# A change to a kernel

A Trainium2 kernel in raw Bass. Each change is traced through the code before it is run; then its result is given, and at the end why.

## The inputs

The reference program's inputs, by name, type and shape:

~~~text
x: float32 [128, 384, 14, 14]
L0_conv_qw: float32 [256, 384]
L0_conv_qb: float32 [256]
L0_conv_q_s: float32 [256]
L0_conv_q_t: float32 [256]
L0_conv_kw: float32 [256, 384]
L0_conv_kb: float32 [256]
L0_conv_k_s: float32 [256]
L0_conv_k_t: float32 [256]
L0_conv_vw: float32 [1024, 384]
L0_conv_vb: float32 [1024]
L0_conv_v_s: float32 [1024]
L0_conv_v_t: float32 [1024]
L0_conv_lvw: float32 [1024, 3, 3]
L0_conv_lvb: float32 [1024]
L0_conv_lv_s: float32 [1024]
L0_conv_lv_t: float32 [1024]
L0_conv_th1w: float32 [8, 8]
L0_conv_th1b: float32 [8]
L0_conv_th2w: float32 [8, 8]
L0_conv_th2b: float32 [8]
L0_conv_ab: float32 [8, 196]
L0_conv_pw: float32 [384, 1024]
L0_conv_pb: float32 [384]
L0_conv_p_s: float32 [384]
L0_conv_p_t: float32 [384]
~~~

## The kernel

This version passes the check below. Parts that the changes do not touch are left out, as marked.

~~~python
import numpy as np
import concourse.bass as bass
from concourse import mybir
from contextlib import ExitStack
BATCH, DIM, RES = 128, 384, 14
PIX = RES * RES
NH, KD, D = 8, 32, 128
DH = NH * D
GROUPS, GC = 32, DIM // 32
P = 128
PAIRS = BATCH // 2
CT = DIM // P
QT = NH * KD // P
VT = DH // P
COLS = 2 * PIX
HP = NH * RES
PITCH = RES + 1
HALF = RES // 2 * PITCH
ROWS = 112
BLK = 32
BLOCKS = 7
QUADS = P // BLK
PART = VT * BLK
TURNED = 2 * BLOCKS * PART
WIDE, REST = 8 * RES, 6 * RES
SCORES = NH * PIX
HR = P // KD
VPAD = 32 * PITCH
ACC_ROWS = 2 * RES + 1
IMG = (RES + 1) * RES
ACC = ACC_ROWS * RES
WINDOW = (2 * RES - 1) * RES
BANK = 512
TAPS = [k for k in range(9) if k != 4]
SCALE = KD ** -0.5
EPS = 1e-5
RUN = CT * PIX
SUM_SCALE, SQUARE_SCALE = 2.0 ** -10, 2.0 ** -5
NPAR = 3 * 12 + 3 * CT + 3 * VT + 9 * VT
def build(nc, A, out):
    f32, f32r = mybir.dt.float32, mybir.dt.float32r
    ALU, ACT = mybir.AluOpType, mybir.ActivationFunctionType
    MUL, ADD, SUB = ALU.mult, ALU.add, ALU.subtract
    with ExitStack() as ctx:
        def sb(name, shape, dt=f32):
            return ctx.enter_context(nc.sbuf_tensor(name, shape, dt))
        def over(name, shape, skip=0):
            with nc.sbuf_tensor(f"{name}_skip", [P, max(skip, 1)], f32) if skip else ExitStack():
                with nc.sbuf_tensor(name, shape, f32r) as tensor:
                    return tensor
        def sem(name):
            return ctx.enter_context(nc.semaphore(name))
# ... lines 53 to 77 left out
        qa = sb("qa", [P, 4 * RES * HP])
# ... lines 79 to 84 left out
        o_hi = sb("o_hi", [P, VT, COLS], f32r)
        o_lo = over("o_lo", [P, VT, COLS])
        stage_wp = sb("stage_wp", [P, VT * COLS])
        shared = sb("shared", [P, VT * ACC + 4 * DH + CT * COLS])
        psA = ctx.enter_context(nc.psum_tensor("psA", [P, 2, BANK], f32))
        psL = ctx.enter_context(nc.psum_tensor("psL", [P, 2, BANK], f32))
        psM = ctx.enter_context(nc.psum_tensor("psM", [P, 2, BANK], f32))
        psC = ctx.enter_context(nc.psum_tensor("psC", [P, 2, BANK], f32))
        vt_at, res_at = VT * ACC, VT * ACC + 4 * DH
        acc = shared[:, 0:vt_at].rearrange("p (c n) -> p c n", c=VT)
        vt = shared[:, vt_at:vt_at + 4 * DH].rearrange("p (i j n) -> p i j n", i=2, j=2)
        res = shared[:, res_at:].rearrange("p (i k n) -> p i k n", i=2, k=CT)
        abx = shared[0:HP, vt_at:vt_at + WINDOW]
        heads_at = VT // 2 * ACC
        by_head = shared[0:HP, heads_at:heads_at + 2 * RES * PIX].rearrange("p (i n) -> p i n", i=2)
        q, k = [qk_room[:, n * QT * COLS:(n + 1) * QT * COLS].rearrange("p (k n) -> p k n", k=QT) for n in range(2)]
        unused = qk_room[:, 4 * COLS:].rearrange("p (s n) -> p s n", s=2)
        scores = qa[0:WIDE, :].rearrange("p (i c h n) -> p i c h n", i=2, c=2, h=NH)
        turned = qa[:, 0:TURNED].rearrange("p (i b c n) -> p i b c n", i=2, b=BLOCKS, c=VT)
        raw = [v.rearrange("p (j n) -> p j n", j=2) for v in (qa[:, TURNED:TURNED + 2 * DH], qk_room[:, 0:2 * DH])]
        by_key = nc.dram_tensor("by_key", (2, BLOCKS * BLK, DH), f32, kind="Internal").ap()
        attn = qa[0:HALF, :].rearrange("p (i j g n) -> p i j g n", i=2, j=2, g=NH)
        stage_w = qa[:, 0:CT * 12 * P].rearrange("p (k m) -> p k m", k=CT)
        stage_p = stage_wp[:, 0:VT * DIM].rearrange("p (k m) -> p k m", k=VT)
        at = [0]
        def part(n, groups):
            v = par[:, at[0]:at[0] + n * groups]
            at[0] += n * groups
            return v.rearrange("p (a c) -> p a c", a=groups) if groups > 1 else v
        qkv_b, qkv_s, qkv_t = part(12, 1), part(12, 1), part(12, 1)
        p_b, p_s, p_t = part(CT, 1), part(CT, 1), part(CT, 1)
# ... lines 116 to 125 left out
        s_x, s_res = sem("s_x"), sem("s_res")
        s_store = sem("s_store")
        s_kron1, s_kron2, s_c = sem("s_kron1"), sem("s_kron2"), sem("s_c")
        s_whi, s_wlo, s_wphi, s_wplo = sem("s_whi"), sem("s_wlo"), sem("s_wphi"), sem("s_wplo")
        s_ones, s_zero, s_biasmm = sem("s_ones"), sem("s_zero"), sem("s_biasmm")
        s_ready = sem("s_ready")
        s_v_mm, s_qk_mm, s_proj_mm = sem("s_v_mm"), sem("s_qk_mm"), sem("s_proj_mm")
        s_logit_mm, s_turned = sem("s_logit_mm"), sem("s_turned")
        s_mix_mm, s_av_mm = sem("s_mix_mm"), sem("s_av_mm")
        s_gsum_mm = sem("s_gsum_mm")
        s_v_sb, s_conv0, s_qk_sb, s_exp = sem("s_v_sb"), sem("s_conv0"), sem("s_qk_sb"), sem("s_exp")
        s_xhi, s_mix_sb, s_relu = sem("s_xhi"), sem("s_mix_sb"), sem("s_relu")
        s_conv, s_score, s_rinv = sem("s_conv"), sem("s_score"), sem("s_rinv")
        s_pout, s_out, s_add, s_olo = sem("s_pout"), sem("s_out"), sem("s_add"), sem("s_olo")
        s_bst, s_mv, s_msq, s_stat = sem("s_bst"), sem("s_mv"), sem("s_msq"), sem("s_stat")
        s_gs, s_gmsq, s_gvar = sem("s_gs"), sem("s_gmsq"), sem("s_gvar")
        s_gsub, s_xn = sem("s_gsub"), sem("s_xn")
        s_score_mm, s_score_a, s_score_v = sem("s_score_mm"), sem("s_score_a"), sem("s_score_v")
        s_moved = [sem(f"s_moved{u}") for u in range(4)]
        s_vt_out, s_vt_sb, s_ones_in = [sem("s_vt_out0"), sem("s_vt_out1")], [sem("s_vt_sb0"), sem("s_vt_sb1")], sem("s_ones_in")
        s_raw = [sem("s_raw0"), sem("s_raw1")]
        s_eps, s_bias, s_rstd, s_xlo, s_mixw = sem("s_eps"), sem("s_bias"), sem("s_rstd"), sem("s_xlo"), sem("s_mixw")
        W_PARTS = [slice(4 * P, 8 * P), slice(0, 4 * P), slice(8 * P, 12 * P)]
        block = ctx.enter_context(nc.Block())
        OUTS = 16 * QUADS
        MOVES = 16 * NH
        N_PAR_DMA = 5
        def keys(img, b):
            return probs[0:HP, img, b, :].rearrange("p (r w) -> p r w", w=PITCH)[:, :, 0:RES]
        def group(b):
            return b // 4
        def score_bank(r):
            return (psL if r < 2 else psM)[:, r % 2, 0:2 * PIX]
        def score_rows(c):
            return WIDE if c == 0 else REST
        UNITS = [(img, c) for img in range(2) for c in range(2)]
        USES = [(img, n) for img in range(2) for n in range(7)]
        def logit_bank(n):
            return (psL if n % 4 < 2 else psM)[0:HP, n % 2, :]
        def mix_bank(use):
            return (psM if use % 4 < 2 else psL)[0:HALF, use % 2, :]
        def t_has_next(t):
            return not isinstance(t, int) or t < PAIRS - 1
        def wait_alone(eng, semaphore, value):
            eng.wait_ge(semaphore, value)
            eng.nop(nofuse=True)
        def rounds(eng, step):
            step(0, True, False)
            with eng.Fori(1, PAIRS - 1) as t:
                step(t, False, False)
            step(PAIRS - 1, False, True)
        @block.sync
        def _(sp):
            def load_x(t):
                sp.dma_start(xs[:, :, :, :].rearrange("p i k n -> p i (k n)"), x_pairs[t]).then_inc(s_x, 16)
            load_x(0)
            sp.dma_start(same[:, :], A["same"]).then_inc(s_gconst, 16)
            w_rows = A["wqkv"].rearrange("(p k) m -> p k m", p=P)
            for n, cols in enumerate(W_PARTS):
                sp.dma_start(stage_w[:, :, cols], w_rows[:, :, cols]).then_inc(s_w[n], 16)
            for dst, src in ((par[:, :], A["par"]), (small[:, :], A["small"]),
                             (abx[:, :], A["abx"]),
                             (mixw[HP:HP + 1, 0, :, :], A["th2b"]), (mixw[HP:HP + 1, 1, :, :], A["th2b"])):
                sp.dma_start(dst, src).then_inc(s_par, 16)
            sp.dma_start(probs[HP:HP + 1, :, :, :].rearrange("p i b n -> p (i b n)"), A["ones"]).then_inc(s_ones_in, 16)
            sp.dma_start(stage_p, A["wp"].rearrange("(k p) m -> p k m", p=P)).then_inc(s_wp, 16)
            def residual(t):
                sp.dma_start(res.rearrange("p i k n -> p i (k n)"), x_pairs[t - 1]).then_inc(s_res, 16)
            def store(t):
                sp.wait_ge(s_out, 3 * t)
                sp.dma_start(o_pairs[t - 1], res.rearrange("p i k n -> p i (k n)")).then_inc(s_store, 16)
                sp.wait_ge(s_store, 16 * t)
            def turned_out(t, img):
                sp.wait_ge(s_turned, 2 * t + img + 1)
                for a in range(QUADS):
                    sp.dma_start(by_key[img].rearrange("(b r) (a n) -> r a b n", r=BLK, a=QUADS)[:, a, :, :],
                                 turned[a * BLK:(a + 1) * BLK, img, :, :, :].rearrange("p b c n -> p b (c n)")
                                 ).then_inc(s_vt_out[img], 16)
            def moves(t, u):
                img, c = UNITS[u]
                sp.wait_ge(s_score_a, 8 * t + 2 * u + 2)
                sp.wait_ge(s_score_v, 8 * t + 2 * u + 2)
                lo, hi = c * WIDE // RES, (c * WIDE + score_rows(c)) // RES
                for h in range(NH):
                    sp.dma_start(by_head[lo * NH + h:(hi - 1) * NH + h + 1:NH, img, :].rearrange("w (b j) -> w b j", b=RES),
                                 scores[0:score_rows(c), img, c, h, :]).then_inc(s_moved[u], 16)
            def keys_in(t, img):
                if img == 0:
                    sp.wait_ge(s_moved[2], MOVES * (t + 1))
                    wait_alone(sp, s_moved[3], MOVES * (t + 1))
                sp.wait_ge(s_vt_out[img], OUTS * (t + 1))
                for jc in range(2):
                    sp.dma_start(raw[img][0:ROWS, jc, :],
                                 by_key[img, jc * HALF:jc * HALF + ROWS, :]).then_inc(s_raw[img], 16)
            def step(t, first, last):
                if not last:
                    sp.wait_ge(s_xhi, t + 1)
                    sp.wait_ge(s_xlo, t + 1)
                    load_x(t + 1)
                if first:
                    sp.wait_ge(s_bias, 1)
                else:
                    sp.wait_ge(s_olo, 8 * t)
                    wait_alone(sp, s_av_mm, 8 * t)
                for u in range(4):
                    moves(t, u)
                turned_out(t, 0)
                turned_out(t, 1)
                keys_in(t, 0)
                keys_in(t, 1)
                if not first:
                    store(t)
                residual(t + 1)
            rounds(sp, step)
            for m in range(CT):
                sp.wait_ge(s_out, 3 * (PAIRS - 1) + m + 1)
                sp.dma_start(o_tiles[PAIRS - 1, m], res[:, :, m, :]).then_inc(s_store, 16)
            sp.wait_ge(s_store, 16 * (PAIRS - 1 + CT))
        @block.tensor
        def _(pe):
            def split3(dst, wlo, whi, rlo, rhi, begin, end):
                for n, (w, r) in enumerate(((wlo, rhi), (whi, rlo), (whi, rhi))):
                    last = nc.tensor.matmul(dst, w, r, start=(begin and n == 0), stop=(end and n == 2))
                return last
            def qkv_tile(m, n):
                for c in range(CT):
                    col = slice(n * P, (n + 1) * P)
                    last = split3(psA[:, m % 2, 0:COLS], w_lo[:, c, col], w_hi[:, c, col],
                                  x_lo[:, :, c, :], x_hi[:, :, c, :], c == 0, c == CT - 1)
                return last
            def group_sums(p):
                nc.tensor.matmul(psA[:, 1, 0:4], same[:, :], mv[:, :, :].rearrange("p i s -> p (i s)"),
                                 start=True, stop=True).then_inc(s_gsum_mm, 1)
            def project(t, m, whole):
                if m == 0:
                    pe.wait_ge(s_v_sb, VT * t + VT - 1) if whole else pe.wait_ge(s_add, 8 * t - 1)
                elif m == 1:
                    pe.wait_ge(s_v_sb, VT * t + VT) if whole else pe.wait_ge(s_add, 8 * t)
                else:
                    pe.wait_ge(s_pout, 3 * (t - 1) + 1)
                for c in range(VT):
                    if m == 0 and c % 2 == 0:
                        pe.wait_ge(s_olo, 8 * (t - 1) + 2 + c)
                    col = slice(m * P, (m + 1) * P)
                    last = split3(psA[:, m % 2, 0:COLS], wp_lo[:, c, col], wp_hi[:, c, col],
                                  o_lo[:, c, :], o_hi[:, c, :], c == 0, c == VT - 1)
                last.then_inc(s_proj_mm, 1)
            pe.wait_ge(s_gconst, 16)
            pe.wait_ge(s_mv, 3)
            group_sums(0)
            def bias_table():
                pe.wait_ge(s_kron1, 1)
                nc.tensor.matmul(psC[0:HP, 0, 0:WINDOW], kron1[:, :, :].rearrange("p g i -> p (g i)"), abx[:, :],
                                 start=True, stop=True).then_inc(s_biasmm, 1)
            def head_scores(t, first, u):
                img, c = UNITS[u]
                if u:
                    pe.wait_ge(s_score_a, 8 * t + 2 * u)
                    pe.wait_ge(s_score_v, 8 * t + 2 * u)
                else:
                    pe.wait_ge(s_qk_sb, 4 * t + 4)
                    if not first:
                        pe.wait_ge(s_mix_sb, 14 * t)
                at_ = img * PIX + c * WIDE
                for kt in range(QT):
                    for r in range(QUADS):
                        part_ = slice(r * KD, (r + 1) * KD)
                        mm = nc.tensor.matmul(score_bank(r)[0:score_rows(c), kt * PIX:(kt + 1) * PIX],
                                              q[part_, kt, at_:at_ + score_rows(c)],
                                              k[part_, kt, img * PIX:(img + 1) * PIX], start=True, stop=True)
                mm.then_inc(s_score_mm, 1)
            def step(t, first, last):
                if first:
                    pe.wait_ge(s_wlo, 1)
                pe.wait_ge(s_xhi, t + 1)
                pe.wait_ge(s_xlo, t + 1)
                for m in range(2):
                    if not first:
# ... lines 304 to 325 left out
                if first:
                    pe.wait_ge(s_v_sb, VT)
                for n in range(RES):
                    img, b0 = n // 7, 2 * (n % 7)
                    if n == 0:
                        pe.wait_ge(s_score_a, 8 * t + 8)
                        pe.wait_ge(s_score_v, 8 * t + 8)
                    if n % 7 == 0:
                        pe.wait_ge(s_moved[2 * img], MOVES * (t + 1))
                        pe.wait_ge(s_moved[2 * img + 1], MOVES * (t + 1))
                    if n >= 4:
                        pe.wait_ge(s_score, 28 * t + 2 * n - 6)
                    nc.tensor.matmul(logit_bank(n)[:, 0:2 * PIX], kron1[:, :, :].rearrange("p g i -> p (g i)"),
                                     by_head[:, img, b0 * PIX:(b0 + 2) * PIX], start=True, stop=True
                                     ).then_inc(s_logit_mm, 1)
                    if n == 2 and not last:
                        pe.wait_ge(s_v_sb, VT * (t + 1))
                        pe.wait_ge(s_stat, 4 * (t + 1))
                        group_sums(t + 1)
# ... lines 345 to 350 left out
                for use, (img, n) in enumerate(USES):
# ... lines 352 to 358 left out
                    for jc in range(2):
                        for b in range(2):
                            mm = nc.tensor.matmul(bank[:, jc, :, b, :],
                                                  probs[0:HP + 1, img, 2 * n + b, jc * HALF:(jc + 1) * HALF],
                                                  mixw[0:HP + 1, img, 2 * n + b, :].rearrange("p (g i) -> p g i", g=NH),
                                                  start=True, stop=True)
                    mm.then_inc(s_mix_mm, 1)
                if first:
                    pe.wait_ge(s_wplo, VT)
# ... lines 368 to 374 left out
                for u in range(8):
# ... lines 376 to 378 left out
                    for e in range(2):
                        g = 2 * n + e
                        for jc in range(2):
                            mm = nc.tensor.matmul(psA[:, u % 2, e * PIX:(e + 1) * PIX],
                                                  vt[0:HALF, img, jc, g * D:(g + 1) * D], attn[:, img, jc, g, :],
                                                  start=(jc == 0), stop=(jc == 1))
                    mm.then_inc(s_av_mm, 1)
            rounds(pe, step)
            for m in range(CT):
                project(PAIRS, m, False)
        @block.scalar
        def _(act):
            def x_high(p):
                act.wait_ge(s_xn, 2 * (p + 1))
                nc.scalar.copy(x_hi[:, :, :, :], xs[:, :, :, :]).then_inc(s_xhi, 1)
            def weights_high(n):
                act.wait_ge(s_w[n], 16)
                nc.scalar.copy(w_hi[:, :, W_PARTS[n]], stage_w[:, :, W_PARTS[n]]).then_inc(s_whi, 1)
            weights_high(0)
            weights_high(1)
            x_high(0)
            weights_high(2)
            def conv_centre(t, first, c):
                act.wait_ge(s_v_sb, VT * t + c + 1)
                if not first and c % 2 == 0:
                    act.wait_ge(s_olo, 8 * (t - 1) + c + 2)
                if c >= VT // 2:
                    act.wait_ge(s_logit_mm, 14 * t + c - 2)
                src = vpad[:, c, PITCH + 1:PITCH + 1 + ACC_ROWS * PITCH].rearrange("p (r w) -> p r w", w=PITCH)
                nc.scalar.activation(acc[:, c, :].rearrange("p (r w) -> p r w", w=RES), src[:, :, 0:RES],
                                     ACT.Identity, bias=l_t[:, c:c + 1], scale=taps[:, c, 4:5]).then_inc(s_conv0, 1)
            def relu(t, u):
                n, img = divmod(u, 2)
                act.wait_ge(s_add, 8 * t + u + 1)
                a = acc[:, 2 * n:2 * n + 2, img * IMG:img * IMG + PIX]
                nc.scalar.activation(o_hi[:, 2 * n:2 * n + 2, img * PIX:(img + 1) * PIX], a, ACT.Relu).then_inc(s_relu, 1)
                nc.scalar.activation(a, a, ACT.Relu).then_inc(s_relu, 1)
            def stat(p, i, n):
                func, scale = ((ACT.Copy, SUM_SCALE), (ACT.Square, SQUARE_SCALE))[n]
                act.wait_ge(s_x, 16 * (p + 1))
                if i:
                    act.wait_ge(s_stat, 4 * (p - 1) + n + 1)
                nc.scalar.activation(unused[:, n, :], xs[:, i, :, :].rearrange("p k n -> p (k n)"), func,
                                     scale=scale, accum_out=mv[:, i, n:n + 1]).then_inc(s_stat, 1)
            def group_moments(p):
                act.wait_ge(s_gsum_mm, p + 1)
                nc.scalar.copy(gs[:, :, :].rearrange("p i s -> p (i s)"), psA[:, 1, 0:4]).then_inc(s_gs, 1)
            act.wait_ge(s_ready, 1)
            def score_copy(t, u, r):
                img, c = UNITS[u]
                act.wait_ge(s_score_mm, 4 * t + u + 1)
                nc.scalar.copy(scores[0:score_rows(c), img, c, r:NH:QUADS, :],
                               score_bank(r)[0:score_rows(c), :].rearrange("p (k n) -> p k n", k=QT)
                               ).then_inc(s_score_a, 1)
            def head_major(t, jc):
                act.wait_ge(s_raw[1], 32 * (t + 1))
                nc.scalar.copy(vt[0:HALF, 1, jc, :].rearrange("p (c a n) -> p c a n", c=VT, a=QUADS),
                               raw[1][0:HALF, jc, :].rearrange("p (a c n) -> p c a n", a=QUADS, c=VT)
                               ).then_inc(s_vt_sb[1], 1)
            def projected(t, m):
                act.wait_ge(s_proj_mm, 3 * (t - 1) + m + 1)
                nc.scalar.activation(proj[:, m, :], psA[:, m % 2, 0:COLS], ACT.Identity, bias=p_t[:, m:m + 1],
                                     scale=p_s[:, m:m + 1]).then_inc(s_pout, 1)
            def step(t, first, last):
                def values(m):
                    act.wait_ge(s_v_mm, VT * t + m + 1)
                    at_ = PITCH + 1
                    dst = vpad[:, m, at_:at_ + 2 * PITCH * PITCH].rearrange("p (i r w) -> p i r w", i=2, w=PITCH)
                    nc.scalar.activation(dst[:, :, 0:RES, 0:RES],
                                         psA[:, m % 2, 0:COLS].rearrange("p (i r w) -> p i r w", i=2, w=RES),
                                         ACT.Identity, bias=qkv_t[:, 4 + m:5 + m],
                                         scale=qkv_s[:, 4 + m:5 + m]).then_inc(s_v_sb, 1)
                def query_or_key(m):
                    act.wait_ge(s_qk_mm, 4 * t + m + 1)
                    src = psA[:, m % 2, 0:COLS]
                    if m < 2:
                        dst = q[:, m, :].rearrange("p (i w b) -> p i b w", i=2, w=RES)
                        src = src.rearrange("p (i b w) -> p i b w", i=2, w=RES)
                    else:
                        dst = k[:, m - 2, :]
                    nc.scalar.activation(dst, src, ACT.Identity, bias=qkv_t[:, m:m + 1],
                                         scale=qkv_s[:, m:m + 1]).then_inc(s_qk_sb, 1)
                if first:
                    act.wait_ge(s_zero, 1)
                else:
                    act.wait_ge(s_turned, 2 * t)
                    act.wait_ge(s_conv, 64 * t)
# ... lines 466 to 491 left out
                if first:
                    act.wait_ge(s_wp, 16)
                    nc.scalar.copy(wp_hi[:, :, :], stage_p).then_inc(s_wphi, 1)
                CENTRES = {8: 4, 11: 5, 23: 6, 25: 7}
                if not first:
# ... lines 497 to 512 left out
                for use, (img, n) in enumerate(USES):
                    act.wait_ge(s_mix_mm, 14 * t + use + 1)
                    if use == 0:
                        act.wait_ge(s_vt_out[0], OUTS * (t + 1))
                        act.wait_ge(s_vt_out[1], OUTS * (t + 1))
                        act.wait_ge(s_moved[2], MOVES * (t + 1))
                    if use == 7:
                        act.wait_ge(s_moved[3], MOVES * (t + 1))
                        act.wait_ge(s_vt_sb[0], 2 * (t + 1))
                    src = mix_bank(use)[:, 0:4 * HP].rearrange("p (j g m) -> p j g m", j=2, g=NH)
                    nc.scalar.copy(attn[:, img, :, :, 2 * n * RES:(2 * n + 2) * RES], src).then_inc(s_mix_sb, 1)
                    if use in (3, 6):
                        head_major(t, use // 4)
# ... lines 526 to 537 left out
        def _(dve):
            nc.vector.memset(mhalf[:, :], -0.5)
            nc.vector.memset(eps[:, :], EPS).then_inc(s_eps, 1)
            def constants():
                dve.wait_ge(s_par, 16 * N_PAR_DMA)
                for dst, src, delta, signal in ((kron2, th2r, delta2, s_kron2), (kron1, th1r, delta1, s_kron1)):
                    nc.vector.tensor_tensor(dst[:, :, :], src.unsqueeze(2).broadcast_to([HP, NH, RES]),
                                            delta.unsqueeze(1).broadcast_to([HP, NH, RES]), MUL).then_inc(signal, 1)
                nc.vector.tensor_tensor(qkv_b, qkv_b, qkv_s, MUL)
                nc.vector.tensor_tensor(p_b, p_b, p_s, MUL)
# ... lines 548 to 554 left out
                dve.wait_ge(s_c, 2)
                nc.vector.tensor_scalar(qkv_t[:, 0:QT], qkv_t[:, 0:QT], SCALE, None, MUL).then_inc(s_ready, 1)
            def first_stats():
                dve.wait_ge(s_x, 16)
                for n in range(4):
                    i, half = divmod(n, 2)
                    src = xs[:, i, :, :].rearrange("p k n -> p (k n)")
                    nc.vector.bn_stats(bst[:, i, half, :],
                                       src[:, half * (RUN // 2):(half + 1) * (RUN // 2)]).then_inc(s_bst, 1)
                wait_alone(dve, s_bst, 4)
                for i in range(2):
# ... lines 566 to 570 left out
                dve.wait_ge(s_msq, 2)
                nc.vector.tensor_scalar(mv[:, :, :], mv[:, :, :], RUN * SUM_SCALE, None, MUL).then_inc(s_mv, 1)
            def first_deviation():
                dve.wait_ge(s_gsum_mm, 1)
                nc.vector.tensor_copy(gs[:, :, :].rearrange("p i s -> p (i s)"), psA[:, 1, 0:4]).then_inc(s_gs, 1)
                dve.wait_ge(s_gs, 1)
                nc.vector.tensor_tensor(g_msq[:, :], gs[:, :, 0], gs[:, :, 0], MUL).then_inc(s_gmsq, 1)
                dve.wait_ge(s_gmsq, 1)
                nc.vector.scalar_tensor_tensor(g_sub[:, :], gs[:, :, 1], EPS, g_msq[:, :], ADD, SUB).then_inc(s_gsub, 1)
            def weights_low(n):
                dve.wait_ge(s_whi, n + 1)
                nc.vector.tensor_tensor(w_lo[:, :, W_PARTS[n]], stage_w[:, :, W_PARTS[n]],
                                        w_hi[:, :, W_PARTS[n]].bitcast(f32), SUB).then_inc(s_wlo, 1)
            first_stats()
            first_deviation()
            dve.wait_ge(s_rstd, 1)
            for i in range(2):
                nc.vector.tensor_scalar(xs[:, i, :, :], xs[:, i, :, :], gs[:, i, 0:1], rstd[:, i:i + 1], SUB, MUL).then_inc(s_xn, 1)
            weights_low(0)
            dve.wait_ge(s_xhi, 1)
            nc.vector.tensor_tensor(x_lo[:, :, :, :], xs[:, :, :, :],
                                    x_hi[:, :, :, :].bitcast(f32), SUB).then_inc(s_xlo, 1)
            constants()
            weights_low(1)
            weights_low(2)
            dve.wait_ge(s_biasmm, 1)
            nc.vector.tensor_scalar(bias[:, :], psC[0:HP, 0, 0:WINDOW], th1b, None, ADD).then_inc(s_bias, 1)
            def conv(t, first, c0, n):
                tap, e = divmod(n, 2)
# ... lines 600 to 609 left out
                nc.vector.scalar_tensor_tensor(a if tap == 7 else sums, src, taps[:, c, TAPS[tap]:TAPS[tap] + 1],
                                               a if tap == 0 else sums, MUL, ADD).then_inc(s_conv, 1)
            def step(t, first, last):
                todo = iter([(c, n) for c in range(0, VT, 2) for n in range(16)])
                def convs(count):
                    for _ in range(count):
                        nxt = next(todo, None)
                        if nxt:
                            conv(t, first, *nxt)
                def score_copies(u):
                    img, c = UNITS[u]
                    dve.wait_ge(s_score_mm, 4 * t + u + 1)
                    for r in (2, 3):
                        nc.vector.tensor_copy(scores[0:score_rows(c), img, c, r:NH:QUADS, :],
                                              score_bank(r)[0:score_rows(c), :].rearrange("p (k n) -> p k n", k=QT)
                                              ).then_inc(s_score_v, 1)
                def turn(img):
                    dve.wait_ge(s_v_sb, VT * (t + 1))
                    for u in (img, img + 1):
                        dve.wait_ge(s_moved[u], MOVES * (t + 1))
                    at_ = PITCH + 1 + img * PITCH * PITCH
                    nc.vector.transpose(turned[:, img, :, :, :].rearrange("p b c n -> p c b n"),
                                        vpad[:, :, at_:at_ + BLOCKS * BLK].rearrange("p c (b n) -> p c b n", b=BLOCKS)
                                        ).then_inc(s_turned, 1)
                if first:
                    dve.wait_ge(s_bias, 1)
                    dve.wait_ge(s_ones, 1)
                convs(13)
                if first:
                    dve.wait_ge(s_wlo, CT)
                for u in range(4):
                    score_copies(u)
                    convs(2 if u < 3 else 3)
                for n in range(RES):
                    wait_alone(dve, s_logit_mm, 14 * t + n + 1)
                    for r in (2 * n, 2 * n + 1):
                        img, b = divmod(r, RES)
                        at_ = (RES - 1 - b) * RES
                        nc.vector.tensor_tensor_reduce(
                            out=keys(img, b),
                            in0=logit_bank(n)[:, (r % 2) * PIX:(r % 2 + 1) * PIX].rearrange("p (r w) -> p r w", w=RES),
                            in1=bias[:, at_:at_ + PIX].rearrange("p (r w) -> p r w", w=RES),
                            scale=-1.0, scalar=3.4028234e38, op0=ADD, op1=ALU.min,
                            accum_out=nmax[:, img, b:b + 1]).then_inc(s_score, 1)
                    if n in (3, 7):
                        turn(n // 4)
                        convs(2)
                    if n == 11:
                        convs(5)
                    if n == 10:
                        dve.wait_ge(s_exp, 28 * t + 14)
                        if not first:
                            dve.wait_ge(s_mixw, 8 * t)
                        nc.vector.reciprocal(rinv[:, 0, :], rowsum[:, 0, :]).then_inc(s_rinv, 1)
                convs(3)
                dve.wait_ge(s_exp, 28 * t + 28)
                nc.vector.reciprocal(rinv[:, 1, :], rowsum[:, 1, :]).then_inc(s_rinv, 1)
                convs(22)
                if first:
                    dve.wait_ge(s_wplo, VT)
                else:
                    dve.wait_ge(s_proj_mm, 3 * t)
                for u in range(8):
                    n, img = divmod(u, 2)
                    if u == 6:
                        convs(64)
                    dve.wait_ge(s_conv, 64 * t + 16 * (n + 1))
                    dve.wait_ge(s_av_mm, 8 * t + u + 1)
                    a = acc[:, 2 * n:2 * n + 2, img * IMG:img * IMG + PIX]
                    nc.vector.tensor_tensor(a, psA[:, u % 2, 0:COLS].rearrange("p (c n) -> p c n", c=2), a,
                                            ADD).then_inc(s_add, 1)
                    convs(1)
            rounds(dve, step)
        @block.gpsimd
        def _(pool):
            nc.gpsimd.memset(vpad[:, :, :], 0.0).then_inc(s_zero, 1)
            nc.gpsimd.memset(probs[0:HP, :, :, :].rearrange("p i b (r w) -> p (i b r) w", w=PITCH)[:, :, RES], 1.0
                             ).then_inc(s_ones, 1)
            def reciprocal_deviation(p):
                pool.wait_ge(s_gs, p + 1)
                nc.gpsimd.tensor_tensor(g_msq[:, :], gs[:, :, 0], gs[:, :, 0], MUL).then_inc(s_gmsq, 1)
                nc.gpsimd.tensor_tensor(g_var[:, :], gs[:, :, 1], eps[:, :], ADD).then_inc(s_gvar, 1)
                wait_alone(pool, s_gmsq, p + 1)
                wait_alone(pool, s_gvar, p)
                nc.gpsimd.tensor_tensor(g_sub[:, :], g_var[:, :], g_msq[:, :], SUB).then_inc(s_gsub, 1)
                wait_alone(pool, s_gsub, p + 1)
                nc.gpsimd.tensor_tensor(rstd[:, :], g_sub[:, :], mhalf[:, :], ALU.pow).then_inc(s_rstd, 1)
            def normalise(p):
                wait_alone(pool, s_rstd, p + 1)
                for i in range(2):
                    nc.gpsimd.tensor_scalar(xs[:, i, :, :], xs[:, i, :, :], gs[:, i, 0:1], rstd[:, i:i + 1],
                                            SUB, MUL).then_inc(s_xn, 1)
            def x_low(p):
                pool.wait_ge(s_xhi, p + 1)
                nc.gpsimd.tensor_tensor(x_lo[:, :, :, :], xs[:, :, :, :],
                                        x_hi[:, :, :, :].bitcast(f32), SUB).then_inc(s_xlo, 1)
            def residual(t, m):
                wait_alone(pool, s_pout, 3 * (t - 1) + m + 1)
                nc.gpsimd.tensor_tensor(res[:, :, m, :], proj[:, m, :].rearrange("p (i n) -> p i n", i=2),
                                        res[:, :, m, :], ADD).then_inc(s_out, 1)
            def low(t, first, u):
                n, img = divmod(u, 2)
                if u == 0 and not first:
                    pool.wait_ge(s_proj_mm, 3 * t)
                wait_alone(pool, s_relu, 16 * t + 2 * u + 2)
                a = acc[:, 2 * n:2 * n + 2, img * IMG:img * IMG + PIX]
                sl = (slice(None), slice(2 * n, 2 * n + 2), slice(img * PIX, (img + 1) * PIX))
                nc.gpsimd.tensor_tensor(o_lo[sl], a, o_hi[sl].bitcast(f32), SUB).then_inc(s_olo, 1)
            def head_major(t, jc):
                if jc == 0:
                    wait_alone(pool, s_logit_mm, 14 * t + 11)
                wait_alone(pool, s_raw[0], 32 * (t + 1))
                nc.gpsimd.tensor_copy(vt[0:HALF, 0, jc, :].rearrange("p (c a n) -> p c a n", c=VT, a=QUADS),
                                      raw[0][0:HALF, jc, :].rearrange("p (a c n) -> p c a n", a=QUADS, c=VT)
                                      ).then_inc(s_vt_sb[0], 1)
            def mixing_weights(t, first, img):
                if not first:
                    pool.wait_ge(s_mix_mm, 14 * (t - 1) + 7 * (img + 1))
                pool.wait_ge(s_rinv, 2 * t + img + 1)
                for b0 in range(0, RES, 4):
                    nb = min(4, RES - b0)
                    k2 = kron2[:, :, :].rearrange("p g i -> p (g i)").unsqueeze(1).broadcast_to([HP, nb, HP])
                    nc.gpsimd.tensor_tensor(mixw[0:HP, img, b0:b0 + nb, :], k2,
                                            rinv[:, img, b0:b0 + nb].unsqueeze(2).broadcast_to([HP, nb, HP]),
                                            MUL).then_inc(s_mixw, 1)
# ... lines 735 to 739 left out
            def step(t, first, last):
                if first:
                    pool.wait_ge(s_wphi, 1)
                    for c in range(VT):
                        wait_alone(pool, s_score, 2 * c + 2)
                        nc.gpsimd.tensor_tensor(wp_lo[:, c, :], stage_p[:, c, :], wp_hi[:, c, :].bitcast(f32),
                                                SUB).then_inc(s_wplo, 1)
                if not last:
                    reciprocal_deviation(t + 1)
                    normalise(t + 1)
                if not first:
                    pool.wait_ge(s_res, 16 * t)
                    residual(t, 0)
                    residual(t, 1)
                mixing_weights(t, first, 0)
                head_major(t, 0)
                head_major(t, 1)
                mixing_weights(t, first, 1)
                if not first:
                    residual(t, 2)
                low(t, first, 0)
                if not last:
                    pool.wait_ge(s_v_mm, VT * (t + 1))
                    if not first:
                        pool.wait_ge(s_out, 3 * t)
                    x_low(t + 1)
                for u in range(1, 8):
                    low(t, first, u)
            rounds(pool, step)
            pool.wait_ge(s_res, 16 * PAIRS)
            for m in range(CT):
                residual(PAIRS, m)
def kernel(**inputs):
    import concourse.bacc as bacc
    from concourse.bass_utils import run_bass_kernel_spmd
    a = {n.replace("L0_conv_", ""): np.asarray(v) for n, v in inputs.items()}
    def tiles(v):
        return v.reshape(-1, P).T
    def threes(v):
        return v.reshape(P, CT)
    def triple(f):
        return np.concatenate([tiles(a[f("q")]), tiles(a[f("k")]), tiles(a[f("v")])], axis=1)
# ... lines 782 to 784 left out
    arrays = {
# ... lines 786 to 794 left out
        "small": np.concatenate([np.tile(a["th1w"].T, (RES, 1)), np.repeat(a["th2w"].T, RES, axis=0),
                                 np.tile(np.eye(RES, dtype=np.float32), (NH, 1)),
# ... lines 797 to 799 left out
        "th2b": np.tile(np.repeat(a["th2b"], RES), RES).reshape(1, RES, HP),
# ... lines 801 to 803 left out
    for name, v in arrays.items():
        v = np.ascontiguousarray(v)
        feeds[f"in_{name}"] = v
        aps[name] = nc.dram_tensor(f"in_{name}", v.shape, mybir.dt.from_np(v.dtype), kind="ExternalInput").ap()
    out = nc.dram_tensor("out", (BATCH, DIM, PIX), mybir.dt.float32, kind="ExternalOutput").ap()
# ... lines 809 to 812 left out
~~~

## The check

Each version is built for the chip and then run in the instruction-level simulator with its race detector on. The run must end, and the outputs must be finite and agree with the reference within bounds. A version can fail by a data race, a semaphore race, a deadlock, NaN or inf, wrong values, a read of memory that it has not written, or a refusal by the build. The simulator fills memory that was never written with NaN and refuses most reads of bytes that still belong to an earlier tile. The race detector takes semaphore waits and drains, with what follows from them, as order. Queue order serves between TensorE's matmuls and transposes, except in the row-tile case below; on another engine it does not order a compute instruction's write after an earlier compute instruction's read, whatever the distance. It also counts as data races, when nothing orders them, two engines on one PSUM bank and 32-partition quadrant, reads included; two matmuls from different row tiles of one tiling mode into one bank and quadrant; and two Pool instructions in which different Q7 cores both read or both write the same 16 partitions, the cores being counted from each operand's start partition. A wait on an engine's compute instruction covers its earlier compute instructions. Most reads of SBUF or PSUM bytes last written under another tensor's name are refused, padding included.

## Change 1, to the kernel above

~~~diff
--- before.py
+++ after.py
@@ -22,7 +22,8 @@
 QUADS = P // BLK
 PART = VT * BLK
 TURNED = 2 * BLOCKS * PART
-WIDE, REST = 8 * RES, 6 * RES
+UNIT = PIX // 2
+ROWS_B = RES // 2
 SCORES = NH * PIX
 HR = P // KD
 VPAD = 32 * PITCH
@@ -99,7 +100,7 @@
         by_head = shared[0:HP, heads_at:heads_at + 2 * RES * PIX].rearrange("p (i n) -> p i n", i=2)
         q, k = [qk_room[:, n * QT * COLS:(n + 1) * QT * COLS].rearrange("p (k n) -> p k n", k=QT) for n in range(2)]
         unused = qk_room[:, 4 * COLS:].rearrange("p (s n) -> p s n", s=2)
-        scores = qa[0:WIDE, :].rearrange("p (i c h n) -> p i c h n", i=2, c=2, h=NH)
+        scores = qa[0:UNIT, :].rearrange("p (i c h n) -> p i c h n", i=2, c=2, h=NH)
         turned = qa[:, 0:TURNED].rearrange("p (i b c n) -> p i b c n", i=2, b=BLOCKS, c=VT)
         raw = [v.rearrange("p (j n) -> p j n", j=2) for v in (qa[:, TURNED:TURNED + 2 * DH], qk_room[:, 0:2 * DH])]
         by_key = nc.dram_tensor("by_key", (2, BLOCKS * BLK, DH), f32, kind="Internal").ap()
@@ -137,6 +138,7 @@
         s_xhi, s_mix_sb, s_relu = sem("s_xhi"), sem("s_mix_sb"), sem("s_relu")
         s_conv, s_score, s_rinv = sem("s_conv"), sem("s_score"), sem("s_rinv")
         s_pout, s_out, s_add, s_olo = sem("s_pout"), sem("s_out"), sem("s_add"), sem("s_olo")
+        s_olo_v = sem("s_olo_v")
         s_bst, s_mv, s_msq, s_stat = sem("s_bst"), sem("s_mv"), sem("s_msq"), sem("s_stat")
         s_gs, s_gmsq, s_gvar = sem("s_gs"), sem("s_gmsq"), sem("s_gvar")
         s_gsub, s_xn = sem("s_gsub"), sem("s_xn")
@@ -156,8 +158,6 @@
             return b // 4
         def score_bank(r):
             return (psL if r < 2 else psM)[:, r % 2, 0:2 * PIX]
-        def score_rows(c):
-            return WIDE if c == 0 else REST
         UNITS = [(img, c) for img in range(2) for c in range(2)]
         USES = [(img, n) for img in range(2) for n in range(7)]
         def logit_bank(n):
@@ -205,10 +205,10 @@
                 img, c = UNITS[u]
                 sp.wait_ge(s_score_a, 8 * t + 2 * u + 2)
                 sp.wait_ge(s_score_v, 8 * t + 2 * u + 2)
-                lo, hi = c * WIDE // RES, (c * WIDE + score_rows(c)) // RES
+                cols = slice(c * UNIT * RES, (c + 1) * UNIT * RES)
                 for h in range(NH):
-                    sp.dma_start(by_head[lo * NH + h:(hi - 1) * NH + h + 1:NH, img, :].rearrange("w (b j) -> w b j", b=RES),
-                                 scores[0:score_rows(c), img, c, h, :]).then_inc(s_moved[u], 16)
+                    sp.dma_start(by_head[h::NH, img, cols].rearrange("w (b j) -> w b j", b=ROWS_B),
+                                 scores[0:UNIT, img, c, h, :]).then_inc(s_moved[u], 16)
             def keys_in(t, img):
                 if img == 0:
                     sp.wait_ge(s_moved[2], MOVES * (t + 1))
@@ -225,7 +225,8 @@
                 if first:
                     sp.wait_ge(s_bias, 1)
                 else:
-                    sp.wait_ge(s_olo, 8 * t)
+                    wait_alone(sp, s_olo, 6 * t)
+                    wait_alone(sp, s_olo_v, 2 * t)
                     wait_alone(sp, s_av_mm, 8 * t)
                 for u in range(4):
                     moves(t, u)
@@ -265,7 +266,7 @@
                     pe.wait_ge(s_pout, 3 * (t - 1) + 1)
                 for c in range(VT):
                     if m == 0 and c % 2 == 0:
-                        pe.wait_ge(s_olo, 8 * (t - 1) + 2 + c)
+                        pe.wait_ge(s_olo, 6 * (t - 1) + 2 + c) if c < 6 else pe.wait_ge(s_olo_v, 2 * t)
                     col = slice(m * P, (m + 1) * P)
                     last = split3(psA[:, m % 2, 0:COLS], wp_lo[:, c, col], wp_hi[:, c, col],
                                   o_lo[:, c, :], o_hi[:, c, :], c == 0, c == VT - 1)
@@ -286,12 +287,12 @@
                     pe.wait_ge(s_qk_sb, 4 * t + 4)
                     if not first:
                         pe.wait_ge(s_mix_sb, 14 * t)
-                at_ = img * PIX + c * WIDE
+                at_ = (2 * img + c) * UNIT
                 for kt in range(QT):
                     for r in range(QUADS):
                         part_ = slice(r * KD, (r + 1) * KD)
-                        mm = nc.tensor.matmul(score_bank(r)[0:score_rows(c), kt * PIX:(kt + 1) * PIX],
-                                              q[part_, kt, at_:at_ + score_rows(c)],
+                        mm = nc.tensor.matmul(score_bank(r)[0:UNIT, kt * PIX:(kt + 1) * PIX],
+                                              q[part_, kt, at_:at_ + UNIT],
                                               k[part_, kt, img * PIX:(img + 1) * PIX], start=True, stop=True)
                 mm.then_inc(s_score_mm, 1)
             def step(t, first, last):
@@ -332,6 +333,7 @@
                         pe.wait_ge(s_score_v, 8 * t + 8)
                     if n % 7 == 0:
                         pe.wait_ge(s_moved[2 * img], MOVES * (t + 1))
+                    if n % 7 == 3:
                         pe.wait_ge(s_moved[2 * img + 1], MOVES * (t + 1))
                     if n >= 4:
                         pe.wait_ge(s_score, 28 * t + 2 * n - 6)
@@ -401,7 +403,7 @@
             def conv_centre(t, first, c):
                 act.wait_ge(s_v_sb, VT * t + c + 1)
                 if not first and c % 2 == 0:
-                    act.wait_ge(s_olo, 8 * (t - 1) + c + 2)
+                    act.wait_ge(s_olo, 6 * (t - 1) + c + 2) if c < 6 else act.wait_ge(s_olo_v, 2 * t)
                 if c >= VT // 2:
                     act.wait_ge(s_logit_mm, 14 * t + c - 2)
                 src = vpad[:, c, PITCH + 1:PITCH + 1 + ACC_ROWS * PITCH].rearrange("p (r w) -> p r w", w=PITCH)
@@ -427,8 +429,8 @@
             def score_copy(t, u, r):
                 img, c = UNITS[u]
                 act.wait_ge(s_score_mm, 4 * t + u + 1)
-                nc.scalar.copy(scores[0:score_rows(c), img, c, r:NH:QUADS, :],
-                               score_bank(r)[0:score_rows(c), :].rearrange("p (k n) -> p k n", k=QT)
+                nc.scalar.copy(scores[0:UNIT, img, c, r:NH:QUADS, :],
+                               score_bank(r)[0:UNIT, :].rearrange("p (k n) -> p k n", k=QT)
                                ).then_inc(s_score_a, 1)
             def head_major(t, jc):
                 act.wait_ge(s_raw[1], 32 * (t + 1))
@@ -452,8 +454,8 @@
                     act.wait_ge(s_qk_mm, 4 * t + m + 1)
                     src = psA[:, m % 2, 0:COLS]
                     if m < 2:
-                        dst = q[:, m, :].rearrange("p (i w b) -> p i b w", i=2, w=RES)
-                        src = src.rearrange("p (i b w) -> p i b w", i=2, w=RES)
+                        dst = q[:, m, :].rearrange("p (u w b) -> p u b w", u=4, w=RES)
+                        src = src.rearrange("p (u b w) -> p u b w", u=4, w=RES)
                     else:
                         dst = k[:, m - 2, :]
                     nc.scalar.activation(dst, src, ACT.Identity, bias=qkv_t[:, m:m + 1],
@@ -620,8 +622,8 @@
                     img, c = UNITS[u]
                     dve.wait_ge(s_score_mm, 4 * t + u + 1)
                     for r in (2, 3):
-                        nc.vector.tensor_copy(scores[0:score_rows(c), img, c, r:NH:QUADS, :],
-                                              score_bank(r)[0:score_rows(c), :].rearrange("p (k n) -> p k n", k=QT)
+                        nc.vector.tensor_copy(scores[0:UNIT, img, c, r:NH:QUADS, :],
+                                              score_bank(r)[0:UNIT, :].rearrange("p (k n) -> p k n", k=QT)
                                               ).then_inc(s_score_v, 1)
                 def turn(img):
                     dve.wait_ge(s_v_sb, VT * (t + 1))
@@ -634,7 +636,7 @@
                 if first:
                     dve.wait_ge(s_bias, 1)
                     dve.wait_ge(s_ones, 1)
-                convs(13)
+                convs(14)
                 if first:
                     dve.wait_ge(s_wlo, CT)
                 for u in range(4):
@@ -653,9 +655,9 @@
                             accum_out=nmax[:, img, b:b + 1]).then_inc(s_score, 1)
                     if n in (3, 7):
                         turn(n // 4)
-                        convs(2)
+                        convs(3)
                     if n == 11:
-                        convs(5)
+                        convs(7)
                     if n == 10:
                         dve.wait_ge(s_exp, 28 * t + 14)
                         if not first:
@@ -664,11 +666,17 @@
                 convs(3)
                 dve.wait_ge(s_exp, 28 * t + 28)
                 nc.vector.reciprocal(rinv[:, 1, :], rowsum[:, 1, :]).then_inc(s_rinv, 1)
-                convs(22)
+                convs(17)
                 if first:
                     dve.wait_ge(s_wplo, VT)
                 else:
                     dve.wait_ge(s_proj_mm, 3 * t)
+                def low(u):
+                    n, img = divmod(u, 2)
+                    dve.wait_ge(s_relu, 16 * t + 2 * u + 2)
+                    sl = (slice(None), slice(2 * n, 2 * n + 2), slice(img * PIX, (img + 1) * PIX))
+                    nc.vector.tensor_tensor(o_lo[sl], acc[:, 2 * n:2 * n + 2, img * IMG:img * IMG + PIX],
+                                            o_hi[sl].bitcast(f32), SUB).then_inc(s_olo_v, 1)
                 for u in range(8):
                     n, img = divmod(u, 2)
                     if u == 6:
@@ -763,7 +771,7 @@
                     if not first:
                         pool.wait_ge(s_out, 3 * t)
                     x_low(t + 1)
-                for u in range(1, 8):
+                for u in range(1, 6):
                     low(t, first, u)
             rounds(pool, step)
             pool.wait_ge(s_res, 16 * PAIRS)
~~~

### Trace

1. Hunks in order.
- Constants: WIDE and REST go; UNIT = 98 and ROWS_B = 7 come.
- `scores` takes qa rows 0:98; `score_rows` is removed.
- New semaphore `s_olo_v`.
- SP `moves`: all 14 `w` partitions per head, columns `c*1372:(c+1)*1372`.
- SP `step`: `s_olo` 8t becomes `s_olo` 6t plus `s_olo_v` 2t.
- PE `project`: c = 6 waits on `s_olo_v`, smaller c on 6 per pair.
- PE `head_scores`: 98 rows per unit.
- PE logits: the wait on the odd `s_moved` moves from n%7 == 0 to n%7 == 3.
- ACT `conv_centre`: c = 6 waits on `s_olo_v`; `score_copy` takes 98 rows; the `q` layout becomes u=4.
- DVE: `score_copies` takes 98 rows; `convs` counts shift; a local `low(u)` is defined.
- Pool: `low` runs for u in 1..5 instead of 1..7.

2. Shapes of the score units. `qa` has 4*14*112 = 6272 columns; `(i c h n)` is 2*2*8*196 = 6272. The `q` row has 392 = 4*14*7 columns, so `(u w b)` with u=4, w=14 gives b=7. The PSUM source `(u b w)` gives image i, half c as u = 2i+c, with b the 7 rows of that half. `at_ = (2*img+c)*98` picks the same unit, ending at 392 for the last. Matmul output is 98 partitions in a bank per row group, 392 fp32 columns, below 512. Each r keeps its own bank, so different row tiles do not share one. Shapes agree.

3. Do the moves put data where logits expect it? `by_head[h::NH, img, cols]` has 14 partitions (h, h+8, ..., h+104) with 7 blocks of 196. The source has 98 partitions in order w*7+b, each of 196. Both walk (w, b, j). For c = 1 the columns run 1372:2744, which is 14*196. The destination's partition step lies in dim 0, as the Trainium skill's DMA page requires. In bounds, and correctly placed.

4. Is the later wait on the second half sound? Logit n reads b0 = 2*(n%7) and b0+1. For n%7 = 0, 1, 2 that is b 0..5, all in c = 0. For n%7 = 3 it is b 6 and 7, and 7 belongs to c = 1; the new `if n % 7 == 3` waits just there. Closed for these reads.

5. Does anything write over `by_head` too soon? It starts at 4*406 = 1624 in `shared`. acc c = 7 covers `by_head` offsets 1218..1624, which is b 6..8, read last by n = 4; `conv_centre` waits for `s_logit_mm` 14t+5. Those bytes' unit 1 moves came before n = 3, so they come before that write. Pool's vt for image 0 covers offsets 1624..3672, into image 1's b 4, read at n = 9; it waits for 14t+11. That wait includes n = 10, which waited for `s_moved[3]`. Closed.

6. Reuse of `qa`: units are 1568 columns each. turned image 0 is 0..1792 (units 0, 1) and image 1 is 1792..3584 (units 1, 2). `turn` waits for `s_moved[img]` and `s_moved[img+1]`, exactly these. raw[0] is 3584..5632, units 2 and 3, and `keys_in` waits for both. Closed.

7. Conv counts. Before: 13 + 9 + 4 + 5 + 3 + 22 = 56. After: 14 + 9 + 6 + 7 + 3 + 17 = 56. The n == 11 burst now reaches 36, so convs 32..35 touch channels 4 and 5 inside the logit loop. Could that block against ACT? `conv_centre` for 4 and 5 needs logits 2 and 3 of the pair; DVE has passed twelve by then. The lines of `conv` and the ACT lines that place CENTRES are left out, so their full order is not decided here. No failure is shown.

8. The split of `low`. Pool runs `low(t, first, 0)` and then u = 1..5, each incrementing `s_olo`: 6 per pair. The waits for c = 0, 2, 4 ask 6(t-1)+2, +4, +6, matching u = 1, 3, 5. SP's 6*t matches. Pool's side is consistent. Channels 6 and 7 of `o_lo` (u = 6, 7) now need another writer.

9. Who writes them, and who increments `s_olo_v`? The only `then_inc(s_olo_v, 1)` is inside DVE's new `def low(u)`, a function local to `step`. Is it called? The DVE loop after it reads `for u in range(8):`, `if u == 6: convs(64)`, two waits, the `tensor_tensor` with `then_inc(s_add, 1)`, then `convs(1)`, then `rounds(dve, step)`. There is no call. DVE's `step` is printed without a gap. `conv`, partly left out, is defined outside `step` and cannot see this local name. Pool's `low(t, first, u)` is its own function and increments `s_olo`. So no instruction is emitted, and `s_olo_v` stays 0.

10. First trip, t = 0, first is true. SP waits on `s_bias`; `conv_centre` skips its wait because `not first` is false. No printed wait of pair 0 needs `s_olo_v`, so pair 0 can advance. The printed pair-0 work shows no new fault from steps 2 to 8.

11. Second trip, t = 1. SP issues load_x(2) once `s_xhi` and `s_xlo` reach 2, passes `s_olo` >= 6, then stands at `wait_alone(sp, s_olo_v, 2)` with the value 0. Its moves for t = 1 are never issued, so `s_moved[0]` never reaches 2*MOVES and PE stops at logit 0 at the latest. `project(1, 0, ...)` also waits for `s_olo_v` >= 2 before c = 6, and ACT's `conv_centre(1, False, 6)` asks for the same 2. A middle trip and the last ask 2t, never met either.

12. Could uninitialised `o_lo` be met before this? Channels 6 and 7 would be read by PE at c = 6, but the `s_olo_v` wait precedes that read. ACT's next centre write over acc 6 is held the same way. The missing values therefore never reach an output.

13. Weighing: geometry, moves and counts close. The decisive fault is certain on every schedule: DVE's `low` is defined but never called, so waits for `s_olo_v` >= 2 in the second pair last for ever. The forecast is a hang.

Verdict before the run: it deadlocks (chance of passing: 2 in 100).

### Result

The version deadlocked.

~~~text
DeadlockException: Deadlock detected!
simulate(): machine quiescent with 21 timeline(s) still parked — deadlock:
  The program has branches, so an instruction said to be still to come may never run.
  Core 0: SP is stuck at I-149 (EventSemaphore): s_olo_v (Sem142) is 0 and must be >= 2. Nothing found on this core adds to it.
  Core 0: ACT is stuck at I-2023 (Activation, kernel.py:504): s_score (Sem136) is 28 and must be >= 29. DVE I-3813 (ISA, kernel.py:650) would add 1, but comes 2 instructions after I-2909, where DVE is stuck; 55 more instructions would add to it.
  Core 0: DVE is stuck at I-2909 (EventSemaphore, just before kernel.py:650): s_logit_mm (Sem123)
~~~

## Trying a fix

Steps 9 and 11 found this fault: SP at I-149 sees `s_olo_v` at 0, needs 2, and nothing adds to it. DVE has to call its `low` for u = 6 and 7 in every pair. After the `s_add` loop, neither call delays an addition that `relu` awaits.

~~~diff
--- before.py
+++ after.py
@@ -688,4 +688,6 @@
                                             ADD).then_inc(s_add, 1)
                     convs(1)
+                low(6)
+                low(7)
             rounds(dve, step)
         @block.gpsimd
~~~

Two increments per pair match every printed wait for `s_olo_v`. The `s_relu` waits of 16t + 14 and 16t + 16 order the reads; `s_proj_mm` 3t, or `s_wplo` in the first pair, orders the overwrite of `o_lo`. Risks are left-out ACT lines that place `relu` behind next-pair DVE work, a left-out `s_olo` count of 8, and conv order in later pairs, which the hang hid. These look unlikely, so a pass is expected. Chance of passing: 85 in 100.

The patched version passed the check.

The run confirms that two DVE calls per pair end the hang and keep the results within bounds; the patched version was not run on a chip. It cures the fault: the missing values are now computed and signalled, and each call waits for the `relu` whose outputs it reads. Since DVE's queue is in order, its next pair's `convs(14)` also come after the last `relu`, an order that follows from where the calls stand. The forecast guessed at left-out ACT lines, an `s_olo` count and conv order; the pass bears those guesses out for the check.

## Why change 1 failed

A wait for a count ends only if instructions that are actually emitted add that much. A `then_inc` inside a function that nothing calls adds nothing. The rule comes from the code and the message. Before the change, Pool's `for u in range(1, 8)` computed channels 6 and 7 and signalled them on `s_olo`, 8 per pair. A chip would hang too (not run), since the Trainium skill's page on debugging hangs names unsatisfiable semaphore waits as a cause.

The trace in hindsight. The forecast was right. Step 9 decided it, by finding `def low(u)` without a call, and step 11 placed the stop at t = 1. Recounted: convs are 56 before the addition loop, before and after the change (13+9+4+5+3+22 and 14+9+6+7+3+17), and Pool's `low` runs 6 times per pair. Step 7 left the order of `conv` against the ACT centres open because lines are left out; the pass of the patched version, which keeps those counts, settles that doubt for the check. The same pass bears out the geometry, the later wait and the reuse of `by_head` and `qa` in steps 2 to 6 there, not on a chip, though no run tested those hunks alone.

To carry over. When a change moves work to another engine under a new semaphore, find the call that emits the incrementing instruction, not only the helper that defines it, and count its increments per round against every wait.
